# A change to a kernel

A Trainium2 kernel in Tile for eight cores. Each change is traced through the code before it is run; then its result is given, and at the end why.

## The inputs

From the reference program:

~~~python
kernel_name = 'mk_xattn_ffn_d1_seqx_r2_e02f20'
~~~

The reference program's inputs, by name, type and shape, before any split over the cores:

~~~text
x: bfloat16 [4, 1024, 1024]
ctx_512: bfloat16 [4, 1024, 256]
L0_xattn_W0: bfloat16 [8, 256, 128]
L0_xattn_a_self0: bfloat16 [8, 128]
L0_xattn_a_neigh0: bfloat16 [8, 128]
L0_xattn_b0: bfloat16 [8, 128]
L0_xattn_W1: bfloat16 [8, 1024, 128]
L0_xattn_a_self1: bfloat16 [8, 128]
L0_xattn_a_neigh1: bfloat16 [8, 128]
L0_xattn_b1: bfloat16 [8, 128]
L0_ffn_Wr: bfloat16 [1024, 1]
L0_ffn_br: bfloat16 [1]
L0_ffn_W1: bfloat16 [1024, 4096]
L0_ffn_b1: bfloat16 [4096]
L0_ffn_W2: bfloat16 [4096, 1024]
L0_ffn_b2: bfloat16 [1024]
~~~

## The kernel

This version passes the check below.

~~~python
from contextlib import ExitStack
import numpy as np
from concourse import bass, mybir
from concourse.libnrt import PhysicalAddress, logical_to_physical_core_id, get_dma_mask_from_physical
from concourse.masks import make_identity
BF16 = mybir.dt.bfloat16
F32 = mybir.dt.float32
I32 = mybir.dt.int32
ALU = mybir.AluOpType
AF = mybir.ActivationFunctionType
AX = mybir.AxisListType
ET = mybir.EngineType
NARMS = 256
P = 128
D = 1024
EPS = 1e-5
MASK = 1e10
def input_shard_spec():
    return {}
def route(arm, rank):
    lg = arm.logical - arm.logical % 8 + rank
    ph = logical_to_physical_core_id(lg, arm.node_id_4 & 1, trn_type="TRN2")
    pa = PhysicalAddress.from_phys(ph)
    return dict(pid=pa.pnc, routing_id=pa.rid, dma_engine_mask=get_dma_mask_from_physical(arm.pa.phys, ph))
def kernel(tc, ins, outs):
    nc = tc.nc
    out_rows = outs[0][:, :, :].flatten_outer_dims()
    x8 = ins["x"][:, :, :].rearrange("b (h n) d -> (b h) n d", h=2)
    ctx8 = ins["ctx_512"][:, :, :].rearrange("b (h n) d -> (b h) n d", h=2)
    tab = np.zeros((8, P, 12), np.float32)
    for c in range(8):
        for t in range(4):
            n = c * 512 + t * 128 + np.arange(P)
            tab[c, :, t] = n // 64
            tab[c, :, 4 + t] = n % 64
        tab[c, :, 8] = 0.5 if c % 2 else -0.5
    tab_d = nc.inline_tensor(tab, name="core_table")
    with tc.sbuf_pool(name="shared", bufs=1) as sh, tc.sbuf_pool(name="wts", bufs=1) as wp, \
            tc.sbuf_pool(name="work", bufs=1) as sb, tc.psum_pool(name="ps", bufs=1) as pp:
        f_rem = sh.tile([P, 4, D], BF16, name="f_rem")
        l_rem = sh.tile([P, 4], F32, name="l_rem")
        fx_rem = sh.tile([P, D + 8], BF16, name="fx_rem")
        r_rem = sh.tile([P, D], BF16, name="r_rem")
        rbox = sh.tile([P, 3, D + 2], BF16, name="rbox")
        inbox = [nc.dram_tensor(f"inbox{t}", [7, P, D], BF16) for t in range(4)]
        def psum(shape, dtype=F32):
            return pp.tile(shape, dtype, name="acc", tag="acc", bufs=4)
        pid = nc.sync.partition_id()
        half = pid % 2
        opid = nc.s_assert_within(pid + 1 - half * 2, 0, 7)
        stack = ExitStack()
        ep = stack.enter_context(tc.sbuf_pool(name="early", bufs=1))
        x_sb = sb.tile([P, 4, D], BF16, name="x_sb")
        def load_x(a, b):
            for k in range(2):
                nc.sync.dma_start(
                    out=x_sb[:, a:b, k * 512:(k + 1) * 512],
                    in_=x8[bass.ds(pid, 1), a * P:b * P, bass.ds((half if k == 0 else 1 - half) * 512, 512)].rearrange("c (t p) d -> p (c t) d", p=P))
        ctx_sb = ep.tile([P, 8, 256], BF16, name="ctx_sb")
        w0_sb = ep.tile([P, 2, D], BF16, name="w0_sb")
        b0_sb = wp.tile([1, D], BF16, name="b0_sb")
        b1_sb = wp.tile([1, D], BF16, name="b1_sb")
        w1_sb = wp.tile([P, 8, 8, 128], BF16, name="w1_sb")
        w1_in = ins["L0_xattn_W1"][:, :, :].rearrange("h (p k) o -> p h (k o)", k=8)
        load_x(0, 1)
        load_x(1, 2)
        for k, i in ((0, pid), (1, opid)):
            nc.sync.dma_start(out=ctx_sb[:, 4 * k:4 * k + 4, :], in_=ctx8[bass.ds(i, 1), :, :].rearrange("c (t p) f -> p (c t) f", p=P))
        load_x(2, 4)
        for j in range(2):
            nc.sync.dma_start(out=w0_sb[:, j].rearrange("p (h o) -> p h o", h=8),
                              in_=ins["L0_xattn_W0"][:, :, :].rearrange("h (p j) o -> j p h o", j=2)[j])
        nc.sync.dma_start(out=b0_sb[:], in_=ins["L0_xattn_b0"][:, :].rearrange("h o -> (h o)").unsqueeze(0))
        for h in range(0, 8, 4):
            nc.sync.dma_start(out=w1_sb[:, h:h + 4].rearrange("p h k o -> p h (k o)"), in_=w1_in[:, h:h + 4])
        nc.sync.dma_start(out=b1_sb[:], in_=ins["L0_xattn_b1"][:, :].rearrange("h o -> (h o)").unsqueeze(0))
        tab_sb = wp.tile([P, 12], F32, name="tab_sb")
        nc.sync.dma_start(out=tab_sb[:], in_=tab_d[bass.ds(pid, 1), :, :].rearrange("c p f -> p (c f)"))
        wr_sb = wp.tile([P, D], BF16, name="wr_sb")
        nc.sync.dma_start(out=wr_sb[:], in_=ins["L0_ffn_Wr"][:, :].rearrange("d o -> (d o)").partition_broadcast(P))
        br_sb = wp.tile([P, 1], BF16, name="br_sb")
        nc.sync.dma_start(out=br_sb[:], in_=ins["L0_ffn_br"][:].partition_broadcast(P))
        b2_sb = wp.tile([1, D], BF16, name="b2_sb")
        nc.sync.dma_start(out=b2_sb[:], in_=ins["L0_ffn_b2"][:].unsqueeze(0))
        fb1_sb = wp.tile([16, P], BF16, name="fb1_sb")
        nc.sync.dma_start(out=fb1_sb[:], in_=ins["L0_ffn_b1"][bass.ds(half * 2048, 2048)].rearrange("(i p) -> i p", p=P))
        wf1 = wp.tile([P, 8, 2048], BF16, name="wf1")
        wf1_in = ins["L0_ffn_W1"][:, bass.ds(half * 2048, 2048)].rearrange("(k p) f -> p k f", p=P)
        wf2 = wp.tile([P, 16, D], BF16, name="wf2")
        wf2_in = ins["L0_ffn_W2"][bass.ds(half * 2048, 2048), :].rearrange("(k p) f -> p k f", p=P)
        def load_ffn(i, after):
            for dst, src, n in ((wf1, wf1_in, 2), (wf2, wf2_in, 4)):
                sl = slice(i * n, (i + 1) * n)
                nc.vector.tensor_copy(out=dst[0:1, sl, 0:1], in_=after[0:1, 0:1].unsqueeze(1).broadcast_to([1, n, 1]))
                nc.sync.dma_start(out=dst[:, sl, :], in_=src[:, sl, :])
        ident = wp.tile([P, P], BF16, name="ident")
        make_identity(nc, ident[:])
        ones_row = wp.tile([1, P], BF16, name="ones_row")
        nc.gpsimd.memset(ones_row[:], 1.0)
        mhalf = wp.tile([P, 1], F32, name="mhalf")
        nc.gpsimd.memset(mhalf[:], -0.5)
        ident32 = wp.tile([P, P], F32, name="ident32")
        make_identity(nc, ident32[:])
        ones32 = wp.tile([P, P], F32, name="ones32")
        nc.gpsimd.memset(ones32[:], 1.0)
        iota_s = wp.tile([P, P], F32, name="iota_s")
        nc.gpsimd.iota(iota_s[:], pattern=[[1, P]], base=0, channel_multiplier=0, allow_small_or_imprecise_dtypes=True)
        tie = wp.tile([P, 4, 512], BF16, name="tie")
        nc.gpsimd.memset(tie[:], -0.5)
        nc.gpsimd.affine_select(out=tie[:], in_=tie[:], pattern=[[-128, 4], [1, 512]], compare_op=ALU.is_ge,
                                fill=0.5, base=0, channel_multiplier=-1)
        dpid = nc.vector.partition_id()
        dhalf = dpid % 2
        with tc.collective(replica_groups=[list(range(8))], sems=12,
                           shared_outs=[f_rem[:], l_rem[:], fx_rem[:], r_rem[:], rbox[:]] + [i[:, :, :] for i in inbox]) as cc:
            s_f, s_in, (s_l, s_fx, s_r, s_rb) = cc.sems[0:4], cc.sems[4:8], cc.sems[8:12]
            def swap(dst, src, sem):
                for arm in tc.SwitchCoreId([ET.Pool], n=NARMS):
                    cc.remote_dma(dst, src, remote_sem=sem, **route(arm, (arm.logical % 8) ^ 1))
                cc.wait_inc(sem, 16, acquire=[dst])
            at = sb.tile([P, 8, 512], BF16, name="at")
            f_own = sb.tile([P, 4, D], BF16, name="f_own")
            mv = wp.tile([P, 4, 2], F32, name="mv")
            mx = wp.tile([P, 4], F32, name="mx")
            sc = wp.tile([P, 4], F32, name="sc")
            ex, den, ca, hT = ([None] * 4 for _ in range(4))
            def mask(t):
                xt = x_sb[:, t, :]
                tt = slice(t, t + 1)
                st = sb.tile([P, 2, 6], F32, name="st", bufs=2)
                for c in range(2):
                    nc.vector.bn_stats(out=st[:, c, :], in_=xt[:, c * 512:(c + 1) * 512])
                nc.vector.bn_aggr(out=mv[:, t, :], in_=st[:].rearrange("p a b -> p (a b)"))
                nc.vector.tensor_scalar(out=sc[:, tt], in0=mv[:, t, 1:2], scalar1=EPS, scalar2=None, op0=ALU.add)
                nc.gpsimd.tensor_tensor(out=sc[:, tt], in0=sc[:, tt], in1=mhalf[:], op=ALU.pow)
                m1 = ep.tile([P, 512], BF16, name="m1", bufs=2)
                nc.vector.tensor_tensor(out=m1[:], in0=xt[:, 0:512], in1=xt[:, 512:1024], op=ALU.max)
                nc.vector.tensor_tensor(out=m1[:, 0:256], in0=m1[:, 0:256], in1=m1[:, 256:512], op=ALU.max)
                nc.vector.tensor_reduce(out=mx[:, tt], in_=m1[:, 0:256], axis=AX.X, op=ALU.max)
                dd = ep.tile([P, D], BF16, name="dd", bufs=2)
                nc.vector.tensor_scalar(out=dd[:], in0=xt, scalar1=mx[:, tt], scalar2=MASK, op0=ALU.subtract, op1=ALU.mult)
                ex[t] = ep.tile([P, D], BF16, name="ex", bufs=2)
                den[t] = sb.tile([P, 1], F32, name="den", bufs=2)
                nc.scalar.activation(out=ex[t][:], in_=dd[:], func=AF.Exp, scale=sc[:, tt], accum_out=den[t][:])
            def spread(t):
                nc.vector.reciprocal(out=den[t][:], in_=den[t][:])
                dgn = sb.tile([P, P], BF16, name="dgn", bufs=2)
                nc.vector.tensor_scalar(out=dgn[:], in0=ident[:], scalar1=den[t][:], scalar2=None, op0=ALU.mult)
                at_ps = psum([P, 8, P])
                for j in range(8):
                    nc.tensor.matmul(at_ps[:, j, :], lhsT=ex[t][:, j * P:(j + 1) * P], rhs=dgn[:], start=True, stop=True)
                nc.scalar.copy(out=at[:, :, t * P:(t + 1) * P], in_=at_ps[:])
            def gather_ctx(t):
                c_ps = psum([P, 2, P])
                for f in range(2):
                    for j in range(8):
                        nc.tensor.matmul(c_ps[:, f, :], lhsT=ctx_sb[:, j, f::2], rhs=at[:, j, t * P:(t + 1) * P], start=j == 0, stop=j == 7)
                ca[t] = ep.tile([P, 2, P], BF16, name="ca", bufs=2)
                nc.scalar.copy(out=ca[t][:], in_=c_ps[:])
            def hidden(t):
                z_ps = psum([P, 8, P])
                for k in range(8):
                    nc.tensor.matmul(z_ps[:, k, :], lhsT=b0_sb[:, k::8], rhs=ones_row[:], start=True, stop=False)
                    for f in range(2):
                        nc.tensor.matmul(z_ps[:, k, :], lhsT=w0_sb[:, f, k::8], rhs=ca[t][:, f, :], start=False, stop=f == 1)
                hT[t] = ep.tile([P, 8, P], BF16, name="hT", bufs=2)
                for c in range(2):
                    ks = slice(4 * c, 4 * c + 4)
                    zf = z_ps[:, ks, :].rearrange("p k n -> p (k n)")
                    e0 = sb.tile([P, 512], F32, name="e0h", bufs=3)
                    nc.scalar.activation(out=e0[:], in_=zf, func=AF.Exp)
                    nc.vector.tensor_scalar(out=e0[:], in0=e0[:], scalar1=1.0, scalar2=-1.0, op0=ALU.min, op1=ALU.add)
                    nc.vector.tensor_tensor(out=hT[t][:, ks, :].rearrange("p k n -> p (k n)"), in0=zf, in1=e0[:], op=ALU.max)
            def feat(t):
                f_ps = psum([P, D])
                for c in range(2):
                    cs = slice(c * 512, (c + 1) * 512)
                    for k in range(8):
                        nc.tensor.matmul(f_ps[:, cs], lhsT=hT[t][:, k, :], rhs=w1_sb[:, 4 * c:4 * c + 4, k, :], start=k == 0, stop=k == 7)
                nc.scalar.copy(out=f_own[:, t, :], in_=f_ps[:])
            def send_feat(t):
                swap(f_rem[:, t, :], f_own[:, t, :], s_f[t])
                load_ffn(t, f_own[:, t, :])
            mask(0)
            mask(1)
            spread(0)
            gather_ctx(0)
            mask(2)
            spread(1)
            hidden(0)
            gather_ctx(1)
            mask(3)
            spread(2)
            feat(0)
            hidden(1)
            gather_ctx(2)
            spread(3)
            send_feat(0)
            feat(1)
            hidden(2)
            gather_ctx(3)
            send_feat(1)
            feat(2)
            hidden(3)
            send_feat(2)
            feat(3)
            send_feat(3)
            stack.close()
            lp = stack.enter_context(tc.sbuf_pool(name="late", bufs=1, reuse_waits="tile"))
            y_sb = lp.tile([P, 4, D], BF16, name="y_sb")
            base = lp.tile([P, 4, D], BF16, name="base")
            lg = lp.tile([P, 4], F32, name="lg")
            acc = lp.tile([P, 4, 8], F32, name="sums")
            swr = lp.tile([P, 2], F32, name="swr")
            junk2 = lp.tile([P, D], BF16, name="junk2", bufs=1)
            nc.vector.tensor_scalar(out=junk2[:], in0=wr_sb[:], scalar1=1.0, scalar2=0.0, op0=ALU.mult, op1=ALU.add, accum_out=swr[:, 0:1])
            nm = lp.tile([P, 4], F32, name="nm")
            vs = lp.tile([P, 4], F32, name="vs")
            rs = lp.tile([P, 4], F32, name="rs")
            bsc = lp.tile([P, 4], F32, name="bsc")
            bbi = lp.tile([P, 4], F32, name="bbi")
            z1 = [None] * 4
            def z1_part(t, src, j0):
                for c in range(2):
                    cs = slice(c * 512, (c + 1) * 512)
                    if j0 == 0:
                        nc.tensor.matmul(z1[t][:, cs], lhsT=ones_row[:], rhs=b1_sb[:, cs], start=True, stop=False)
                    for j in range(4):
                        nc.tensor.matmul(z1[t][:, cs], lhsT=at[:, j0 + j, t * P:(t + 1) * P], rhs=src[:, j, cs],
                                         start=False, stop=j0 + j == 7)
            def tail(t):
                tt = slice(t, t + 1)
                e1 = sb.tile([P, D], F32, name="e0", bufs=2)
                x1 = lp.tile([P, D], F32, name="x1", bufs=2)
                junk = lp.tile([P, D], BF16, name="junk", bufs=2)
                for c in range(2):
                    cs = slice(c * 512, (c + 1) * 512)
                    nc.scalar.activation(out=e1[:, cs], in_=z1[t][:, cs], func=AF.Exp)
                    nc.vector.scalar_tensor_tensor(out=e1[:, cs], in0=e1[:, cs], scalar=1.0,
                                                   in1=x_sb[:, t, bass.ds((dhalf if c == 0 else 1 - dhalf) * 512, 512)], op0=ALU.min, op1=ALU.add)
                    nc.vector.scalar_tensor_tensor(out=x1[:, cs], in0=z1[t][:, cs], scalar=0.0, in1=e1[:, cs], op0=ALU.max, op1=ALU.add,
                                                   accum_out=acc[:, t, c:c + 1])
                    nc.scalar.activation(out=junk[:, cs], in_=x1[:, cs], func=AF.Square, accum_out=acc[:, t, 2 + c:3 + c])
                nc.vector.tensor_scalar(out=nm[:, tt], in0=acc[:, t, 0:1], scalar1=acc[:, t, 1:2], scalar2=-1.0 / D, op0=ALU.add, op1=ALU.mult)
                nc.vector.scalar_tensor_tensor(out=junk2[:], in0=x1[:], scalar=1.0, in1=wr_sb[:], op0=ALU.mult, op1=ALU.mult,
                                               accum_out=acc[:, t, 4:5])
                nc.vector.tensor_tensor(out=vs[:, tt], in0=acc[:, t, 2:3], in1=acc[:, t, 3:4], op=ALU.add)
                nc.vector.tensor_tensor(out=acc[:, t, 5:6], in0=nm[:, tt], in1=nm[:, tt], op=ALU.mult)
                nc.vector.scalar_tensor_tensor(out=vs[:, tt], in0=vs[:, tt], scalar=1.0 / D, in1=acc[:, t, 5:6], op0=ALU.mult, op1=ALU.subtract)
                nc.vector.tensor_scalar(out=rs[:, tt], in0=vs[:, tt], scalar1=0.0, scalar2=EPS, op0=ALU.max, op1=ALU.add)
                nc.gpsimd.tensor_tensor(out=rs[:, tt], in0=rs[:, tt], in1=mhalf[:], op=ALU.pow)
                nc.vector.scalar_tensor_tensor(out=acc[:, t, 6:7], in0=nm[:, tt], scalar=swr[:, 0:1], in1=acc[:, t, 4:5], op0=ALU.mult, op1=ALU.add)
                nc.vector.scalar_tensor_tensor(out=lg[:, tt], in0=acc[:, t, 6:7], scalar=rs[:, tt], in1=br_sb[:], op0=ALU.mult, op1=ALU.add)
                nc.vector.tensor_scalar(out=bsc[:, tt], in0=rs[:, tt], scalar1=1.0, scalar2=None, op0=ALU.add)
                nc.vector.tensor_scalar(out=bbi[:, tt], in0=nm[:, tt], scalar1=rs[:, tt], scalar2=-1.0, op0=ALU.mult, op1=ALU.add)
                nc.vector.tensor_scalar(out=y_sb[:, t, :], in0=x1[:], scalar1=nm[:, tt], scalar2=rs[:, tt], op0=ALU.add, op1=ALU.mult)
                nc.scalar.activation(out=base[:, t, :], in_=x1[:], func=AF.Identity, scale=bsc[:, tt], bias=bbi[:, tt])
            def ship_base(t):
                rows = out_rows.rearrange("(s t p) d -> t s p d", t=4, p=P)
                for arm in tc.SwitchCoreId([ET.Pool], n=NARMS):
                    r = arm.logical % 8
                    if r == 0:
                        cc.wait_inc(s_in[t], 3 * 16 + 4 * 8, acquire=[inbox[t][:, :, :]])
                    else:
                        cc.remote_dma(inbox[t][r - 1], base[:, t, :], remote_sem=s_in[t], **route(arm, 0))
                for arm in tc.SwitchCoreId([ET.SP], n=NARMS):
                    if arm.logical % 8 == 0:
                        nc.sync.dma_start(out=rows[t, 0], in_=base[:, t, :])
                        nc.sync.dma_start(out=rows[t, 1:8], in_=inbox[t][:, :, :])
            for t in range(4):
                z1[t] = psum([P, D])
                z1_part(t, f_own, 0)
                if t == 1:
                    z1_part(0, f_rem, 4)
                    tail(0)
                    z1_part(1, f_rem, 4)
                    tail(1)
                    ship_base(0)
                    ship_base(1)
                elif t > 1:
                    z1_part(t, f_rem, 4)
                    tail(t)
                    if t == 2:
                        ship_base(2)
            swap(l_rem[:], lg[:], s_l)
            ship_base(3)
            nlg = lp.tile([P, 4], F32, name="nlg")
            nc.vector.tensor_scalar(out=nlg[:], in0=lg[:], scalar1=-1.0, scalar2=None, op0=ALU.mult)
            lrow = psum([P, D])
            sg = lp.tile([P, 2, 4], F32, name="sg")
            q = lp.tile([P, 2, 4], F32, name="q")
            for i, src in enumerate((lg, l_rem)):
                hc = slice(i * 512, (i + 1) * 512)
                dg = lp.tile([P, 4, P], F32, name="dg", bufs=1)
                nc.vector.tensor_tensor(out=dg[:], in0=ident32[:].unsqueeze(1).broadcast_to([P, 4, P]),
                                        in1=src[:].unsqueeze(2).broadcast_to([P, 4, P]), op=ALU.mult)
                nc.tensor.matmul(lrow[:, hc], lhsT=ones32[:], rhs=dg[:].rearrange("p a b -> p (a b)"), start=True, stop=True)
                for t in range(4):
                    tt = slice(t, t + 1)
                    junk = lp.tile([P, D], BF16, name="junk", bufs=2)
                    nc.scalar.activation(out=junk[:, 0:512], in_=lrow[:, hc], func=AF.Sign, bias=nlg[:, tt], accum_out=sg[:, i, tt])
                    if i == 0:
                        nc.vector.scalar_tensor_tensor(out=junk2[:, 0:512], in0=lrow[:, hc], scalar=lg[:, tt], in1=tie[:, t, :],
                                                       op0=ALU.is_equal, op1=ALU.mult, accum_out=q[:, i, tt])
                    else:
                        nc.vector.tensor_scalar(out=junk2[:, 512:1024], in0=lrow[:, hc], scalar1=lg[:, tt], scalar2=0.0,
                                                op0=ALU.is_equal, op1=ALU.add, accum_out=q[:, i, tt])
            rk = lp.tile([P, 4], F32, name="rk")
            nc.vector.tensor_scalar(out=rk[:], in0=sg[:, 0, :], scalar1=0.5, scalar2=512.0, op0=ALU.mult, op1=ALU.add)
            nc.vector.tensor_tensor(out=rk[:], in0=rk[:], in1=q[:, 0, :], op=ALU.add)
            nc.vector.scalar_tensor_tensor(out=rk[:], in0=sg[:, 1, :], scalar=0.5, in1=rk[:], op0=ALU.mult, op1=ALU.add)
            nc.vector.scalar_tensor_tensor(out=rk[:], in0=q[:, 1, :], scalar=tab_sb[:, 8:9], in1=rk[:], op0=ALU.mult, op1=ALU.add)
            sel = lp.tile([P, 4, P], BF16, name="sel")
            for t in range(4):
                nc.vector.tensor_scalar(out=sel[:, t, :], in0=iota_s[:], scalar1=rk[:, t:t + 1], scalar2=None, op0=ALU.is_equal)
            fx_own = lp.tile([P, D + 8], BF16, name="fx_own")
            fx_ps = psum([P, 8, P])
            for k in range(8):
                for t in range(4):
                    nc.tensor.matmul(fx_ps[:, k, :], lhsT=y_sb[:, t, k * P:(k + 1) * P], rhs=sel[:, t, :], start=t == 0, stop=t == 3)
            lmax = lp.tile([P, 1], F32, name="lmax")
            nc.vector.tensor_reduce(out=lmax[:], in_=lrow[:], axis=AX.X, op=ALU.max)
            nc.vector.tensor_scalar(out=lmax[:], in0=lmax[:], scalar1=-1.0, scalar2=None, op0=ALU.mult)
            en = lp.tile([P, 4], F32, name="en")
            nc.scalar.activation(out=en[:], in_=lg[:], func=AF.Exp, bias=lmax[:])
            cols4 = lp.tile([P, 4, 4], BF16, name="cols4")
            nc.vector.tensor_copy(out=cols4[:, :, 0], in_=en[:])
            nc.vector.tensor_tensor(out=cols4[:, :, 1], in0=en[:], in1=cols4[:, :, 0], op=ALU.subtract)
            nc.vector.tensor_copy(out=cols4[:, :, 2], in_=tab_sb[:, 0:4])
            nc.vector.tensor_copy(out=cols4[:, :, 3], in_=tab_sb[:, 4:8])
            sc_ps = psum([P, 4])
            for t in range(4):
                nc.tensor.matmul(sc_ps[:], lhsT=sel[:, t, :], rhs=cols4[:, t, :], start=t == 0, stop=t == 3)
            nc.vector.tensor_copy(out=fx_own[:, D:D + 8].bitcast(F32), in_=sc_ps[:])
            nc.scalar.copy(out=fx_own[:, 512:1024], in_=fx_ps[:, 4:8, :].rearrange("p a b -> p (a b)"))
            nc.vector.tensor_copy(out=fx_own[:, 0:512], in_=fx_ps[:, 0:4, :].rearrange("p a b -> p (a b)"))
            swap(fx_rem[:], fx_own[:], s_fx)
            b_ps = psum([P, D])
            for c in range(2):
                cs = slice(c * 512, (c + 1) * 512)
                for t in range(4):
                    nc.tensor.matmul(b_ps[:, cs], lhsT=sel[:, t, :], rhs=base[:, t, cs], start=t == 0, stop=t == 3)
            bs = lp.tile([P, D], F32, name="bs")
            nc.vector.tensor_copy(out=bs[:], in_=b_ps[:])
            fb1_ps = psum([P, 16], BF16)
            nc.tensor.transpose(out=fb1_ps[:], in_=fb1_sb[:], identity=ident[0:16, 0:16])
            fb1 = lp.tile([P, 16], F32, name="fb1")
            nc.vector.tensor_copy(out=fb1[:], in_=fb1_ps[:])
            b2h = lp.tile([1, D], BF16, name="b2h")
            nc.vector.tensor_scalar(out=b2h[:], in0=b2_sb[:], scalar1=0.5, scalar2=None, op0=ALU.mult)
            fx = lp.tile([P, 8, P], BF16, name="fx")
            nc.vector.tensor_tensor(out=fx[:].rearrange("p a b -> p (a b)"), in0=fx_own[:, 0:D], in1=fx_rem[:, 0:D], op=ALU.add)
            hid = lp.tile([P, 16, P], BF16, name="hid")
            o_ps = psum([P, D])
            for c in range(2):
                cs = slice(c * 512, (c + 1) * 512)
                nc.tensor.matmul(o_ps[:, cs], lhsT=ones_row[:], rhs=b2h[:, cs], start=True, stop=False)
            for g in range(2):
                g_ps = psum([P, 8, P])
                for q8 in range(8):
                    i = g * 8 + q8
                    for k in range(8):
                        nc.tensor.matmul(g_ps[:, q8, :], lhsT=wf1[:, k, i * P:(i + 1) * P], rhs=fx[:, k, :], start=k == 0, stop=k == 7)
                    nc.scalar.activation(out=hid[:, i, :], in_=g_ps[:, q8, :], func=AF.Gelu, bias=fb1[:, i:i + 1])
            scs = lp.tile([P, 4], F32, name="scs")
            nc.vector.tensor_tensor(out=scs[:], in0=fx_own[:, D:D + 8].bitcast(F32), in1=fx_rem[:, D:D + 8].bitcast(F32), op=ALU.add)
            es = lp.tile([P, 1], F32, name="es")
            nc.vector.tensor_tensor(out=es[:], in0=scs[:, 0:1], in1=scs[:, 1:2], op=ALU.add)
            tot_ps = psum([P, 1])
            nc.tensor.matmul(tot_ps[:], lhsT=ones32[:], rhs=es[:], start=True, stop=True)
            rw = lp.tile([P, 1], F32, name="rw")
            nc.vector.reciprocal(out=rw[:], in_=tot_ps[:])
            nc.vector.tensor_tensor(out=rw[:], in0=rw[:], in1=es[:], op=ALU.mult)
            r_sum = lp.tile([P, D + 2], BF16, name="r_sum")
            nc.vector.scalar_tensor_tensor(out=r_sum[:, D:D + 2].bitcast(I32), in0=scs[:, 2:3], scalar=64.0, in1=scs[:, 3:4],
                                           op0=ALU.mult, op1=ALU.add)
            for i in range(16):
                for c in range(2):
                    cs = slice(c * 512, (c + 1) * 512)
                    nc.tensor.matmul(o_ps[:, cs], lhsT=hid[:, i, :], rhs=wf2[:, i, cs], start=False, stop=i == 15)
            r_own = lp.tile([P, D], BF16, name="r_own")
            nc.vector.scalar_tensor_tensor(out=r_own[:], in0=o_ps[:], scalar=rw[:], in1=bs[:], op0=ALU.mult, op1=ALU.add)
            swap(r_rem[:], r_own[:], s_r)
            nc.vector.tensor_tensor(out=r_sum[:, 0:D], in0=r_own[:], in1=r_rem[:], op=ALU.add)
            for arm in tc.SwitchCoreId([ET.Pool], n=NARMS):
                r = arm.logical % 8
                if r == 0:
                    done = []
                    def scatter(rows):
                        one = nc.gpsimd.indirect_dma_start(
                            out=out_rows, out_offset=bass.IndirectOffsetOnAxis(ap=rows[:, D:D + 2].bitcast(I32), axis=0),
                            in_=rows[:, 0:D], in_offset=None, bounds_check=4095, oob_is_err=False)
                        for d in done:
                            tc.declare_no_dep(one.ins, d, reason="disjoint rows")
                        done.append(one.ins)
                    scatter(r_sum[:])
                    cc.wait_inc(s_rb, 16 + 2 * 8, acquire=[rbox[:]])
                    for b in range(3):
                        scatter(rbox[:, b, :])
                elif r % 2 == 0:
                    cc.remote_dma(rbox[:, r // 2 - 1, :], r_sum[:], remote_sem=s_rb, **route(arm, 0))
            stack.close()
~~~

## The check

Each version is built for the chip and then run in the instruction-level simulator with its race detector on. The run must end, and the outputs must be finite and agree with the reference within bounds. A version can fail by a data race, a semaphore race, a deadlock, NaN or inf, wrong values, a read of memory that it has not written, or a refusal by the build. The simulator fills memory that was never written with NaN and refuses most reads of bytes that still belong to an earlier tile. Tile gives a tile its slot at its first write; tiles of one tag take their slots in the order in which the code first writes them, while other ready work may be reordered; a deadlock over slots is found when the kernel is built.

## Change 1, to the kernel above

~~~diff
--- before.py
+++ after.py
@@ -33,13 +33,13 @@
             n = c * 512 + t * 128 + np.arange(P)
             tab[c, :, t] = n // 64
             tab[c, :, 4 + t] = n % 64
-        tab[c, :, 8] = 0.5 if c % 2 else -0.5
+        tab[c, :, 8:10] = (0.6 * 2.0 ** -23, 1e-30) if c % 2 else 0.0
     tab_d = nc.inline_tensor(tab, name="core_table")
     with tc.sbuf_pool(name="shared", bufs=1) as sh, tc.sbuf_pool(name="wts", bufs=1) as wp, \
             tc.sbuf_pool(name="work", bufs=1) as sb, tc.psum_pool(name="ps", bufs=1) as pp:
         f_rem = sh.tile([P, 4, D], BF16, name="f_rem")
         l_rem = sh.tile([P, 4], F32, name="l_rem")
-        fx_rem = sh.tile([P, D + 8], BF16, name="fx_rem")
+        fx_rem = sh.tile([P, D + 10], BF16, name="fx_rem")
         r_rem = sh.tile([P, D], BF16, name="r_rem")
         rbox = sh.tile([P, 3, D + 2], BF16, name="rbox")
         inbox = [nc.dram_tensor(f"inbox{t}", [7, P, D], BF16) for t in range(4)]
@@ -58,8 +58,8 @@
                     in_=x8[bass.ds(pid, 1), a * P:b * P, bass.ds((half if k == 0 else 1 - half) * 512, 512)].rearrange("c (t p) d -> p (c t) d", p=P))
         ctx_sb = ep.tile([P, 8, 256], BF16, name="ctx_sb")
         w0_sb = ep.tile([P, 2, D], BF16, name="w0_sb")
-        b0_sb = wp.tile([1, D], BF16, name="b0_sb")
-        b1_sb = wp.tile([1, D], BF16, name="b1_sb")
+        b0_sb = ep.tile([P, 8], BF16, name="b0_sb")
+        b1_sb = ep.tile([P, D], BF16, name="b1_sb")
         w1_sb = wp.tile([P, 8, 8, 128], BF16, name="w1_sb")
         w1_in = ins["L0_xattn_W1"][:, :, :].rearrange("h (p k) o -> p h (k o)", k=8)
         load_x(0, 1)
@@ -70,10 +70,10 @@
         for j in range(2):
             nc.sync.dma_start(out=w0_sb[:, j].rearrange("p (h o) -> p h o", h=8),
                               in_=ins["L0_xattn_W0"][:, :, :].rearrange("h (p j) o -> j p h o", j=2)[j])
-        nc.sync.dma_start(out=b0_sb[:], in_=ins["L0_xattn_b0"][:, :].rearrange("h o -> (h o)").unsqueeze(0))
+        nc.sync.dma_start(out=b0_sb[:], in_=ins["L0_xattn_b0"][:, :].rearrange("h o -> (h o)").rearrange("(p k) -> p k", k=8))
         for h in range(0, 8, 4):
             nc.sync.dma_start(out=w1_sb[:, h:h + 4].rearrange("p h k o -> p h (k o)"), in_=w1_in[:, h:h + 4])
-        nc.sync.dma_start(out=b1_sb[:], in_=ins["L0_xattn_b1"][:, :].rearrange("h o -> (h o)").unsqueeze(0))
+        nc.sync.dma_start(out=b1_sb[:], in_=ins["L0_xattn_b1"][:, :].rearrange("h o -> (h o)").partition_broadcast(P))
         tab_sb = wp.tile([P, 12], F32, name="tab_sb")
         nc.sync.dma_start(out=tab_sb[:], in_=tab_d[bass.ds(pid, 1), :, :].rearrange("c p f -> p (c f)"))
         wr_sb = wp.tile([P, D], BF16, name="wr_sb")
@@ -97,18 +97,19 @@
         make_identity(nc, ident[:])
         ones_row = wp.tile([1, P], BF16, name="ones_row")
         nc.gpsimd.memset(ones_row[:], 1.0)
-        mhalf = wp.tile([P, 1], F32, name="mhalf")
-        nc.gpsimd.memset(mhalf[:], -0.5)
-        ident32 = wp.tile([P, P], F32, name="ident32")
-        make_identity(nc, ident32[:])
-        ones32 = wp.tile([P, P], F32, name="ones32")
-        nc.gpsimd.memset(ones32[:], 1.0)
-        iota_s = wp.tile([P, P], F32, name="iota_s")
-        nc.gpsimd.iota(iota_s[:], pattern=[[1, P]], base=0, channel_multiplier=0, allow_small_or_imprecise_dtypes=True)
-        tie = wp.tile([P, 4, 512], BF16, name="tie")
-        nc.gpsimd.memset(tie[:], -0.5)
-        nc.gpsimd.affine_select(out=tie[:], in_=tie[:], pattern=[[-128, 4], [1, 512]], compare_op=ALU.is_ge,
-                                fill=0.5, base=0, channel_multiplier=-1)
+        diag8 = ep.tile([8, 8, P], BF16, name="diag8")
+        nc.gpsimd.memset(diag8[:], 1.0)
+        nc.gpsimd.affine_select(out=diag8[:], in_=diag8[:], pattern=[[1, 8], [0, P]], compare_op=ALU.is_equal,
+                                fill=0.0, base=0, channel_multiplier=-1)
+        warm = wp.tile([P, 512], BF16, name="warm")
+        nc.vector.memset(warm[:], 0.0)
+        tiny = wp.tile([P, 1], F32, name="tiny")
+        nc.scalar.activation(out=tiny[:], in_=warm[:, 0:1], func=AF.Exp)
+        def keep_warm(n, src=None):
+            w_ps = psum([P, 512])
+            for _ in range(n):
+                nc.tensor.matmul(w_ps[:], lhsT=warm[:, 0:P], rhs=warm[:] if src is None else src, start=True, stop=True)
+        keep_warm(20)
         dpid = nc.vector.partition_id()
         dhalf = dpid % 2
         with tc.collective(replica_groups=[list(range(8))], sems=12,
@@ -129,12 +130,11 @@
                 tt = slice(t, t + 1)
                 st = sb.tile([P, 2, 6], F32, name="st", bufs=2)
                 for c in range(2):
-                    nc.vector.bn_stats(out=st[:, c, :], in_=xt[:, c * 512:(c + 1) * 512])
+                    tc.keep_in_program_order(nc.vector.bn_stats(out=st[:, c, :], in_=xt[:, c * 512:(c + 1) * 512]))
                 nc.vector.bn_aggr(out=mv[:, t, :], in_=st[:].rearrange("p a b -> p (a b)"))
-                nc.vector.tensor_scalar(out=sc[:, tt], in0=mv[:, t, 1:2], scalar1=EPS, scalar2=None, op0=ALU.add)
-                nc.gpsimd.tensor_tensor(out=sc[:, tt], in0=sc[:, tt], in1=mhalf[:], op=ALU.pow)
+                nc.gpsimd.tensor_scalar(out=sc[:, tt], in0=mv[:, t, 1:2], scalar1=EPS, scalar2=-0.5, op0=ALU.add, op1=ALU.pow)
                 m1 = ep.tile([P, 512], BF16, name="m1", bufs=2)
-                nc.vector.tensor_tensor(out=m1[:], in0=xt[:, 0:512], in1=xt[:, 512:1024], op=ALU.max)
+                tc.keep_in_program_order(nc.vector.tensor_tensor(out=m1[:], in0=xt[:, 0:512], in1=xt[:, 512:1024], op=ALU.max))
                 nc.vector.tensor_tensor(out=m1[:, 0:256], in0=m1[:, 0:256], in1=m1[:, 256:512], op=ALU.max)
                 nc.vector.tensor_reduce(out=mx[:, tt], in_=m1[:, 0:256], axis=AX.X, op=ALU.max)
                 dd = ep.tile([P, D], BF16, name="dd", bufs=2)
@@ -159,10 +159,13 @@
                 nc.scalar.copy(out=ca[t][:], in_=c_ps[:])
             def hidden(t):
                 z_ps = psum([P, 8, P])
-                for k in range(8):
-                    nc.tensor.matmul(z_ps[:, k, :], lhsT=b0_sb[:, k::8], rhs=ones_row[:], start=True, stop=False)
-                    for f in range(2):
-                        nc.tensor.matmul(z_ps[:, k, :], lhsT=w0_sb[:, f, k::8], rhs=ca[t][:, f, :], start=False, stop=f == 1)
+                for c in range(2):
+                    ks = slice(4 * c, 4 * c + 4)
+                    nc.tensor.matmul(z_ps[:, ks, :].rearrange("p k n -> p (k n)"), lhsT=b0_t[:], rhs=diag8[:, ks, :].rearrange("c k n -> c (k n)"),
+                                     start=True, stop=False)
+                    for k in range(4 * c, 4 * c + 4):
+                        for f in range(2):
+                            nc.tensor.matmul(z_ps[:, k, :], lhsT=w0_sb[:, f, k::8], rhs=ca[t][:, f, :], start=False, stop=k % 4 == 3 and f == 1)
                 hT[t] = ep.tile([P, 8, P], BF16, name="hT", bufs=2)
                 for c in range(2):
                     ks = slice(4 * c, 4 * c + 4)
@@ -177,12 +180,16 @@
                     cs = slice(c * 512, (c + 1) * 512)
                     for k in range(8):
                         nc.tensor.matmul(f_ps[:, cs], lhsT=hT[t][:, k, :], rhs=w1_sb[:, 4 * c:4 * c + 4, k, :], start=k == 0, stop=k == 7)
-                nc.scalar.copy(out=f_own[:, t, :], in_=f_ps[:])
+                nc.vector.tensor_tensor(out=f_own[:, t, :], in0=f_ps[:], in1=b1_sb[:], op=ALU.add)
             def send_feat(t):
                 swap(f_rem[:, t, :], f_own[:, t, :], s_f[t])
                 load_ffn(t, f_own[:, t, :])
             mask(0)
             mask(1)
+            b0_ps = psum([8, P], BF16)
+            nc.tensor.transpose(out=b0_ps[:], in_=b0_sb[:], identity=ident[:])
+            b0_t = ep.tile([8, P], BF16, name="b0_t")
+            nc.vector.tensor_copy(out=b0_t[:], in_=b0_ps[:])
             spread(0)
             gather_ctx(0)
             mask(2)
@@ -205,6 +212,16 @@
             send_feat(2)
             feat(3)
             send_feat(3)
+            ident32 = wp.tile([P, P], F32, name="ident32")
+            make_identity(nc, ident32[:])
+            ones32 = wp.tile([P, P], F32, name="ones32")
+            nc.gpsimd.memset(ones32[:], 1.0)
+            iota_s = wp.tile([P, P], F32, name="iota_s")
+            nc.gpsimd.iota(iota_s[:], pattern=[[1, P]], base=0, channel_multiplier=0, allow_small_or_imprecise_dtypes=True)
+            tie = wp.tile([P, 4, 512], BF16, name="tie")
+            nc.gpsimd.memset(tie[:], -0.5)
+            nc.gpsimd.affine_select(out=tie[:], in_=tie[:], pattern=[[-128, 4], [1, 512]], compare_op=ALU.is_ge,
+                                    fill=0.5, base=0, channel_multiplier=-1)
             stack.close()
             lp = stack.enter_context(tc.sbuf_pool(name="late", bufs=1, reuse_waits="tile"))
             y_sb = lp.tile([P, 4, D], BF16, name="y_sb")
@@ -220,14 +237,12 @@
             bsc = lp.tile([P, 4], F32, name="bsc")
             bbi = lp.tile([P, 4], F32, name="bbi")
             z1 = [None] * 4
-            def z1_part(t, src, j0):
-                for c in range(2):
+            def z1_part(t, src, j0, halves):
+                for c in halves:
                     cs = slice(c * 512, (c + 1) * 512)
-                    if j0 == 0:
-                        nc.tensor.matmul(z1[t][:, cs], lhsT=ones_row[:], rhs=b1_sb[:, cs], start=True, stop=False)
                     for j in range(4):
                         nc.tensor.matmul(z1[t][:, cs], lhsT=at[:, j0 + j, t * P:(t + 1) * P], rhs=src[:, j, cs],
-                                         start=False, stop=j0 + j == 7)
+                                         start=j0 + j == 0, stop=j0 + j == 7)
             def tail(t):
                 tt = slice(t, t + 1)
                 e1 = sb.tile([P, D], F32, name="e0", bufs=2)
@@ -241,16 +256,16 @@
                     nc.vector.scalar_tensor_tensor(out=x1[:, cs], in0=z1[t][:, cs], scalar=0.0, in1=e1[:, cs], op0=ALU.max, op1=ALU.add,
                                                    accum_out=acc[:, t, c:c + 1])
                     nc.scalar.activation(out=junk[:, cs], in_=x1[:, cs], func=AF.Square, accum_out=acc[:, t, 2 + c:3 + c])
+                    nc.vector.scalar_tensor_tensor(out=junk2[:, cs], in0=x1[:, cs], scalar=1.0, in1=wr_sb[:, cs], op0=ALU.mult, op1=ALU.mult,
+                                                   accum_out=acc[:, t, 4 + c:5 + c])
                 nc.vector.tensor_scalar(out=nm[:, tt], in0=acc[:, t, 0:1], scalar1=acc[:, t, 1:2], scalar2=-1.0 / D, op0=ALU.add, op1=ALU.mult)
-                nc.vector.scalar_tensor_tensor(out=junk2[:], in0=x1[:], scalar=1.0, in1=wr_sb[:], op0=ALU.mult, op1=ALU.mult,
-                                               accum_out=acc[:, t, 4:5])
+                nc.vector.tensor_tensor(out=acc[:, t, 6:7], in0=nm[:, tt], in1=nm[:, tt], op=ALU.mult)
                 nc.vector.tensor_tensor(out=vs[:, tt], in0=acc[:, t, 2:3], in1=acc[:, t, 3:4], op=ALU.add)
-                nc.vector.tensor_tensor(out=acc[:, t, 5:6], in0=nm[:, tt], in1=nm[:, tt], op=ALU.mult)
-                nc.vector.scalar_tensor_tensor(out=vs[:, tt], in0=vs[:, tt], scalar=1.0 / D, in1=acc[:, t, 5:6], op0=ALU.mult, op1=ALU.subtract)
-                nc.vector.tensor_scalar(out=rs[:, tt], in0=vs[:, tt], scalar1=0.0, scalar2=EPS, op0=ALU.max, op1=ALU.add)
-                nc.gpsimd.tensor_tensor(out=rs[:, tt], in0=rs[:, tt], in1=mhalf[:], op=ALU.pow)
-                nc.vector.scalar_tensor_tensor(out=acc[:, t, 6:7], in0=nm[:, tt], scalar=swr[:, 0:1], in1=acc[:, t, 4:5], op0=ALU.mult, op1=ALU.add)
-                nc.vector.scalar_tensor_tensor(out=lg[:, tt], in0=acc[:, t, 6:7], scalar=rs[:, tt], in1=br_sb[:], op0=ALU.mult, op1=ALU.add)
+                nc.vector.scalar_tensor_tensor(out=vs[:, tt], in0=vs[:, tt], scalar=1.0 / D, in1=acc[:, t, 6:7], op0=ALU.mult, op1=ALU.subtract)
+                nc.gpsimd.tensor_scalar(out=rs[:, tt], in0=vs[:, tt], scalar1=EPS, scalar2=-0.5, op0=ALU.add, op1=ALU.pow)
+                nc.vector.tensor_tensor(out=acc[:, t, 7:8], in0=acc[:, t, 4:5], in1=acc[:, t, 5:6], op=ALU.add)
+                nc.vector.scalar_tensor_tensor(out=acc[:, t, 7:8], in0=nm[:, tt], scalar=swr[:, 0:1], in1=acc[:, t, 7:8], op0=ALU.mult, op1=ALU.add)
+                nc.vector.scalar_tensor_tensor(out=lg[:, tt], in0=acc[:, t, 7:8], scalar=rs[:, tt], in1=br_sb[:], op0=ALU.mult, op1=ALU.add)
                 nc.vector.tensor_scalar(out=bsc[:, tt], in0=rs[:, tt], scalar1=1.0, scalar2=None, op0=ALU.add)
                 nc.vector.tensor_scalar(out=bbi[:, tt], in0=nm[:, tt], scalar1=rs[:, tt], scalar2=-1.0, op0=ALU.mult, op1=ALU.add)
                 nc.vector.tensor_scalar(out=y_sb[:, t, :], in0=x1[:], scalar1=nm[:, tt], scalar2=rs[:, tt], op0=ALU.add, op1=ALU.mult)
@@ -267,74 +282,82 @@
                     if arm.logical % 8 == 0:
                         nc.sync.dma_start(out=rows[t, 0], in_=base[:, t, :])
                         nc.sync.dma_start(out=rows[t, 1:8], in_=inbox[t][:, :, :])
-            for t in range(4):
+            for t in range(2):
                 z1[t] = psum([P, D])
-                z1_part(t, f_own, 0)
-                if t == 1:
-                    z1_part(0, f_rem, 4)
-                    tail(0)
-                    z1_part(1, f_rem, 4)
-                    tail(1)
-                    ship_base(0)
-                    ship_base(1)
-                elif t > 1:
-                    z1_part(t, f_rem, 4)
-                    tail(t)
-                    if t == 2:
-                        ship_base(2)
+                z1_part(t, f_own, 0, (0, 1))
+            z1_part(0, f_rem, 4, (0, 1))
+            tail(0)
+            z1_part(1, f_rem, 4, (0, 1))
+            tail(1)
+            z1[2] = psum([P, D])
+            z1_part(2, f_own, 0, (0, 1))
+            z1_part(2, f_rem, 4, (0, 1))
+            tail(2)
+            ship_base(0)
+            z1[3] = psum([P, D])
+            for c in range(2):
+                z1_part(3, f_own, 0, (c,))
+                z1_part(3, f_rem, 4, (c,))
+            tail(3)
             swap(l_rem[:], lg[:], s_l)
-            ship_base(3)
             nlg = lp.tile([P, 4], F32, name="nlg")
             nc.vector.tensor_scalar(out=nlg[:], in0=lg[:], scalar1=-1.0, scalar2=None, op0=ALU.mult)
-            lrow = psum([P, D])
-            sg = lp.tile([P, 2, 4], F32, name="sg")
+            lgq = lp.tile([P, 4], F32, name="lgq")
+            nc.vector.tensor_scalar(out=lgq[:], in0=lg[:], scalar1=0.0, scalar2=tab_sb[:, 8:9], op0=ALU.abs_max, op1=ALU.mult)
+            nc.vector.scalar_tensor_tensor(out=lgq[:], in0=lg[:], scalar=tab_sb[:, 9:10], in1=lgq[:], op0=ALU.subtract, op1=ALU.subtract)
+            sg = lp.tile([P, 4], F32, name="sg")
             q = lp.tile([P, 2, 4], F32, name="q")
-            for i, src in enumerate((lg, l_rem)):
-                hc = slice(i * 512, (i + 1) * 512)
-                dg = lp.tile([P, 4, P], F32, name="dg", bufs=1)
+            def logit_row(src, name):
+                dg = lp.tile([P, 4, P], F32, name=name)
                 nc.vector.tensor_tensor(out=dg[:], in0=ident32[:].unsqueeze(1).broadcast_to([P, 4, P]),
                                         in1=src[:].unsqueeze(2).broadcast_to([P, 4, P]), op=ALU.mult)
-                nc.tensor.matmul(lrow[:, hc], lhsT=ones32[:], rhs=dg[:].rearrange("p a b -> p (a b)"), start=True, stop=True)
-                for t in range(4):
-                    tt = slice(t, t + 1)
-                    junk = lp.tile([P, D], BF16, name="junk", bufs=2)
-                    nc.scalar.activation(out=junk[:, 0:512], in_=lrow[:, hc], func=AF.Sign, bias=nlg[:, tt], accum_out=sg[:, i, tt])
-                    if i == 0:
-                        nc.vector.scalar_tensor_tensor(out=junk2[:, 0:512], in0=lrow[:, hc], scalar=lg[:, tt], in1=tie[:, t, :],
-                                                       op0=ALU.is_equal, op1=ALU.mult, accum_out=q[:, i, tt])
-                    else:
-                        nc.vector.tensor_scalar(out=junk2[:, 512:1024], in0=lrow[:, hc], scalar1=lg[:, tt], scalar2=0.0,
-                                                op0=ALU.is_equal, op1=ALU.add, accum_out=q[:, i, tt])
+                row = psum([P, 512])
+                nc.tensor.matmul(row[:], lhsT=ones32[:], rhs=dg[:].rearrange("p a b -> p (a b)"), start=True, stop=True)
+                return row
+            row = logit_row(lg, "dg0")
+            row_sb = lp.tile([P, 512], F32, name="row_sb")
+            nc.scalar.copy(out=row_sb[:], in_=row[:])
+            for t in range(4):
+                tt = slice(t, t + 1)
+                junk = lp.tile([P, D], BF16, name="junk", bufs=2)
+                nc.scalar.activation(out=junk[:, 0:512], in_=row[:], func=AF.Sign, bias=nlg[:, tt], accum_out=sg[:, tt])
+                nc.vector.scalar_tensor_tensor(out=junk2[:, 0:512], in0=row_sb[:], scalar=lg[:, tt], in1=tie[:, t, :],
+                                               op0=ALU.is_equal, op1=ALU.mult, accum_out=q[:, 0, tt])
+            cols5 = lp.tile([P, 4, 5], BF16, name="cols5")
+            left = lp.tile([P, 4], F32, name="left")
+            nc.vector.tensor_copy(out=cols5[:, :, 0], in_=lg[:])
+            nc.vector.tensor_tensor(out=left[:], in0=lg[:], in1=cols5[:, :, 0], op=ALU.subtract)
+            nc.vector.tensor_copy(out=cols5[:, :, 1], in_=left[:])
+            nc.vector.tensor_tensor(out=cols5[:, :, 2], in0=left[:], in1=cols5[:, :, 1], op=ALU.subtract)
+            nc.vector.tensor_copy(out=cols5[:, :, 3], in_=tab_sb[:, 0:4])
+            nc.vector.tensor_copy(out=cols5[:, :, 4], in_=tab_sb[:, 4:8])
             rk = lp.tile([P, 4], F32, name="rk")
-            nc.vector.tensor_scalar(out=rk[:], in0=sg[:, 0, :], scalar1=0.5, scalar2=512.0, op0=ALU.mult, op1=ALU.add)
+            nc.vector.tensor_scalar(out=rk[:], in0=sg[:], scalar1=0.5, scalar2=256.0, op0=ALU.mult, op1=ALU.add)
             nc.vector.tensor_tensor(out=rk[:], in0=rk[:], in1=q[:, 0, :], op=ALU.add)
-            nc.vector.scalar_tensor_tensor(out=rk[:], in0=sg[:, 1, :], scalar=0.5, in1=rk[:], op0=ALU.mult, op1=ALU.add)
-            nc.vector.scalar_tensor_tensor(out=rk[:], in0=q[:, 1, :], scalar=tab_sb[:, 8:9], in1=rk[:], op0=ALU.mult, op1=ALU.add)
+            row = logit_row(l_rem, "dg1")
+            keep_warm(6)
             sel = lp.tile([P, 4, P], BF16, name="sel")
             for t in range(4):
-                nc.vector.tensor_scalar(out=sel[:, t, :], in0=iota_s[:], scalar1=rk[:, t:t + 1], scalar2=None, op0=ALU.is_equal)
-            fx_own = lp.tile([P, D + 8], BF16, name="fx_own")
+                tt = slice(t, t + 1)
+                nc.vector.tensor_scalar(out=junk2[:, 512:1024], in0=row[:], scalar1=lgq[:, tt], scalar2=0.0,
+                                        op0=ALU.is_gt, op1=ALU.add, accum_out=q[:, 1, tt])
+                nc.vector.tensor_scalar(out=sel[:, t, :], in0=iota_s[:], scalar1=q[:, 1, tt], scalar2=rk[:, tt],
+                                        op0=ALU.subtract, op1=ALU.is_equal)
+            ship_base(1)
+            fx_own = lp.tile([P, D + 10], BF16, name="fx_own")
+            sc_ps = psum([P, 5])
+            for t in range(4):
+                nc.tensor.matmul(sc_ps[:], lhsT=sel[:, t, :], rhs=cols5[:, t, :], start=t == 0, stop=t == 3)
             fx_ps = psum([P, 8, P])
             for k in range(8):
                 for t in range(4):
                     nc.tensor.matmul(fx_ps[:, k, :], lhsT=y_sb[:, t, k * P:(k + 1) * P], rhs=sel[:, t, :], start=t == 0, stop=t == 3)
-            lmax = lp.tile([P, 1], F32, name="lmax")
-            nc.vector.tensor_reduce(out=lmax[:], in_=lrow[:], axis=AX.X, op=ALU.max)
-            nc.vector.tensor_scalar(out=lmax[:], in0=lmax[:], scalar1=-1.0, scalar2=None, op0=ALU.mult)
-            en = lp.tile([P, 4], F32, name="en")
-            nc.scalar.activation(out=en[:], in_=lg[:], func=AF.Exp, bias=lmax[:])
-            cols4 = lp.tile([P, 4, 4], BF16, name="cols4")
-            nc.vector.tensor_copy(out=cols4[:, :, 0], in_=en[:])
-            nc.vector.tensor_tensor(out=cols4[:, :, 1], in0=en[:], in1=cols4[:, :, 0], op=ALU.subtract)
-            nc.vector.tensor_copy(out=cols4[:, :, 2], in_=tab_sb[:, 0:4])
-            nc.vector.tensor_copy(out=cols4[:, :, 3], in_=tab_sb[:, 4:8])
-            sc_ps = psum([P, 4])
-            for t in range(4):
-                nc.tensor.matmul(sc_ps[:], lhsT=sel[:, t, :], rhs=cols4[:, t, :], start=t == 0, stop=t == 3)
-            nc.vector.tensor_copy(out=fx_own[:, D:D + 8].bitcast(F32), in_=sc_ps[:])
+            nc.vector.tensor_copy(out=fx_own[:, D:D + 10].bitcast(F32), in_=sc_ps[:])
             nc.scalar.copy(out=fx_own[:, 512:1024], in_=fx_ps[:, 4:8, :].rearrange("p a b -> p (a b)"))
             nc.vector.tensor_copy(out=fx_own[:, 0:512], in_=fx_ps[:, 0:4, :].rearrange("p a b -> p (a b)"))
             swap(fx_rem[:], fx_own[:], s_fx)
+            ship_base(2)
+            ship_base(3)
             b_ps = psum([P, D])
             for c in range(2):
                 cs = slice(c * 512, (c + 1) * 512)
@@ -350,6 +373,24 @@
             nc.vector.tensor_scalar(out=b2h[:], in0=b2_sb[:], scalar1=0.5, scalar2=None, op0=ALU.mult)
             fx = lp.tile([P, 8, P], BF16, name="fx")
             nc.vector.tensor_tensor(out=fx[:].rearrange("p a b -> p (a b)"), in0=fx_own[:, 0:D], in1=fx_rem[:, 0:D], op=ALU.add)
+            scs = lp.tile([P, 5], F32, name="scs")
+            nc.vector.tensor_tensor(out=scs[:], in0=fx_own[:, D:D + 10].bitcast(F32), in1=fx_rem[:, D:D + 10].bitcast(F32), op=ALU.add)
+            ls = lp.tile([P, 1], F32, name="ls")
+            nc.vector.tensor_scalar(out=ls[:], in0=scs[:, 0:1], scalar1=scs[:, 1:2], scalar2=scs[:, 2:3], op0=ALU.add, op1=ALU.add)
+            top_ps = psum([P, 1])
+            nc.tensor.matmul(top_ps[:], lhsT=ones32[0:1, :], rhs=ls[0:1, :], start=True, stop=True)
+            ntop = lp.tile([P, 1], F32, name="ntop")
+            nc.vector.tensor_scalar(out=ntop[:], in0=top_ps[:], scalar1=-1.0, scalar2=None, op0=ALU.mult)
+            es = lp.tile([P, 1], F32, name="es")
+            nc.scalar.activation(out=es[:], in_=ls[:], func=AF.Exp, bias=ntop[:])
+            tot_ps = psum([P, 1])
+            nc.tensor.matmul(tot_ps[:], lhsT=ones32[:], rhs=es[:], start=True, stop=True)
+            rw = lp.tile([P, 1], F32, name="rw")
+            nc.vector.reciprocal(out=rw[:], in_=tot_ps[:])
+            nc.vector.tensor_tensor(out=rw[:], in0=rw[:], in1=es[:], op=ALU.mult)
+            r_sum = lp.tile([P, D + 2], BF16, name="r_sum")
+            nc.vector.scalar_tensor_tensor(out=r_sum[:, D:D + 2].bitcast(I32), in0=scs[:, 3:4], scalar=64.0, in1=scs[:, 4:5],
+                                           op0=ALU.mult, op1=ALU.add)
             hid = lp.tile([P, 16, P], BF16, name="hid")
             o_ps = psum([P, D])
             for c in range(2):
@@ -362,18 +403,6 @@
                     for k in range(8):
                         nc.tensor.matmul(g_ps[:, q8, :], lhsT=wf1[:, k, i * P:(i + 1) * P], rhs=fx[:, k, :], start=k == 0, stop=k == 7)
                     nc.scalar.activation(out=hid[:, i, :], in_=g_ps[:, q8, :], func=AF.Gelu, bias=fb1[:, i:i + 1])
-            scs = lp.tile([P, 4], F32, name="scs")
-            nc.vector.tensor_tensor(out=scs[:], in0=fx_own[:, D:D + 8].bitcast(F32), in1=fx_rem[:, D:D + 8].bitcast(F32), op=ALU.add)
-            es = lp.tile([P, 1], F32, name="es")
-            nc.vector.tensor_tensor(out=es[:], in0=scs[:, 0:1], in1=scs[:, 1:2], op=ALU.add)
-            tot_ps = psum([P, 1])
-            nc.tensor.matmul(tot_ps[:], lhsT=ones32[:], rhs=es[:], start=True, stop=True)
-            rw = lp.tile([P, 1], F32, name="rw")
-            nc.vector.reciprocal(out=rw[:], in_=tot_ps[:])
-            nc.vector.tensor_tensor(out=rw[:], in0=rw[:], in1=es[:], op=ALU.mult)
-            r_sum = lp.tile([P, D + 2], BF16, name="r_sum")
-            nc.vector.scalar_tensor_tensor(out=r_sum[:, D:D + 2].bitcast(I32), in0=scs[:, 2:3], scalar=64.0, in1=scs[:, 3:4],
-                                           op0=ALU.mult, op1=ALU.add)
             for i in range(16):
                 for c in range(2):
                     cs = slice(c * 512, (c + 1) * 512)
~~~

### Trace

1. The hunks, in order.
 - `tab` columns 8:10 now hold a pair on odd cores and 0.0 on even ones. `fx_rem` grows to D+10.
 - `b0_sb` becomes [P, 8] and `b1_sb` [P, D]; both move to `ep`, and their loads change.
 - `mhalf` goes. `ident32`, `ones32`, `iota_s` and `tie` move after `send_feat(3)`. `diag8`, `warm`, `tiny` and `keep_warm(20)` are new, the last on PSUM tag `acc`.
 - `mask` gets `keep_in_program_order` and a GpSimd add/pow.
 - `hidden` puts its bias in with one matmul per bank. `feat` adds `b1_sb` on VectorE. `b0_ps` and `b0_t` are new.
 - `z1_part` takes halves and loses its bias. `tail` splits the router sum over `acc` columns 4 and 5.
 - The z1 loop is unrolled and the `ship_base` calls are moved.
 - Ranking uses `lgq`, `row` and `row_sb`; logits travel as three bf16 pieces in `cols5`.
 - Softmax over the selected logits moves before the FFN.

2. The hidden bias. `b0_sb[p,k]` is b0[8p+k]. The transpose gives `b0_t[c,p]` = b0[8p+c], with shapes [128,8] to [8,128] and bf16 on both sides. `diag8[c,k,n]` keeps 1.0 where k-c is 0. The matmul therefore gives out[p,(k,n)] = b0[8p+k], which is what `lhsT=b0_sb[:, k::8]` gave. All bytes of `b0_t` are written before `hidden(0)`, and the closure resolves the name by then.

3. Do the bank flags hold? Four k times 128 fp32 columns make 2 KiB, one bank. For c=0 the bias matmul has `start=True` over all 512 columns and sets every bit. The eight following matmuls (k=0..3, f=0,1) have `start=False` and add. For c=1 the second bank behaves the same way. Only k%4==3, f=1, the last matmul of each bank, carries `stop`; the Trainium skill's PSUM page says that on hardware `last_mm` has no observable effect and a synchronised mid-group read is allowed. Sums are right.

4. Moving b1. `z1` was at·f + b1; now f_own carries b1 on each core, and f_rem carries the partner's. The 1024 weights of one row, j 0..3 with `f_own` and 4..7 with `f_rem`, sum to 1 after `dgn`, so the bias appears once, up to bf16 rounding. `z1_part` uses `start=j0 + j == 0`: j0=0, j=0 starts each bank and j0=4, j=3 stops it. For t=3 the halves run one after the other in separate banks. `b1_sb` is read last in `feat(3)`, before `stack.close()`.

5. Operands of `mask` and `tail`. `nc.gpsimd.tensor_scalar` reads `mv` and `vs`, both SBUF, so GpSimd touches no PSUM. `mhalf` has no reader left. Does dropping the clamp at 0 invite NaN? The base must fall below -1e-5 first; x1 is a 1024-wide row holding a residual input, with variance far above rounding error. `acc` columns: 0,1 sums, 2,3 squares, 4,5 router halves, 6 the squared mean, 7 the router total; each is written before it is read, and the width is 8.

6. Ranking on own rows. Sum of signs is greater minus less. Rank should be greater + ties before. 0.5·sg + 256 equals greater + half of all ties, self included; `tie` has -0.5 for index ≥ self and +0.5 below. Correction of sign: (greater-less)/2+256 = greater + ties/2, because less = 512-greater-ties. Adding 0.5·before - 0.5·(self+after) leaves greater + before. With no ties, the self term is 0.5-0.5=0. Correct, and integral.

7. Ranking against the partner. Even core: `lgq` = lg, so `is_gt` is strict, as the lower half should win ties. Odd core: lg less 0.6·2^-23·|lg|. For mantissa 1.0 that is 0.6 ulp, or 1.2 of the smaller spacing below; near 2.0 it is 1.2 ulp. Either rounds to exactly the next float down, so `is_gt` means ≥. The 1e-30 covers lg=0. `sel` tests iota - q1 == rk, i.e. rank = rk + q1, with F32 pointer scalars of equal dtype.

8. The payload. `cols5` columns 0..2 sum to lg; columns 3,4 are the indices, all below 128 and exact in bf16. D:D+10 bf16 is 20 bytes, five F32, starting at 2048; sender and receiver have equal shapes. `scs[:,3:4]`·64+`scs[:,4:5]` matches the new columns. `ls[0]` is rank 0, the largest logit, broadcast by a K=1 matmul; es is at most 1 and the total at least 1. No overflow.

9. PSUM slots: `acc` has four slots of two banks. `w_ps` has no reader, so it frees after its matmuls. z1[0] and z1[1] are open together, leaving spare slots for z1[2]. Then `row` 0, `row` 1, `w_ps`, `sc_ps`, `fx_ps`: row 0's readers need only lg and constants. Later `b_ps`, `fb1_ps`, `top_ps`, `tot_ps` are each evacuated by VectorE; `o_ps` stays, with `g_ps` twice. At no point do four open tiles wait on a fifth.

10. Can Pool waits close a cycle across cores? Core 0: `ship_base(0)` waits for all base 0 sends, then swap l, `ship_base(1)`, swap fx, ships 2 and 3. Another core sends without waiting in `ship_base`; its swaps need only its partner. Core 1 needs core 0's l send, which follows core 0's wait on base 0, which core 1 sent earlier. Core 0's wait for base 1 needs sends after each pair's l swap; core 1's l swap is met since core 0 sent l first. Semaphores `s_in[t]` keep one wait each and the same increments.

11. PSUM collisions in the new reads: ScalarE reads `row` for Sign while VectorE uses `row_sb`; `fx_ps` is read by halves, bank 0 by VectorE and bank 1 by ScalarE. Tile orders any same-bank pair of two engines within a tile.

12. Space in bytes, padded to 32. Shared: 8192+32+2080+2048+6176=18528. `wts`: w1 16384, wf1 and wf2 65536, wr and b2 4096, `tie` 4096, three 512 tables 1536, `warm` 1024, ident, ones_row, fb1_sb 768, small 224: 93664. `work`: 24576+14336+704=39616. `late`: y and base 16384, x1 8192, junk 4096, junk2 2048, dg0, dg1, row_sb 6144, bs 4096, hid 4096, fx_own, r_sum 4160, b2h, fx, r_own 6144, sel 1024, small about 832: 57216. Total 209024 against about 212,800. It fits, with under 4 KiB spare. `early` is far below `late`.

13. `keep_in_program_order` has no printed definition; program order on VectorE needs nothing issued later, since mask(2)'s `st` and `m1` slots wait only on mask(0). `is_equal` in `affine_select` and `abs_max` are plain compare and ALU members.

14. Weighing: no fault was found on any schedule. The riskiest new access is the partial-column accumulation in `hidden`, closed by the full-bank `start=True` bias matmul; the tightest resource is SBUF, closed by the sum in step 12. The remaining doubt is a builder check on the new operands. The forecast is a pass.

Verdict before the run: it passes the check (chance of passing: 77 in 100).

### Result

The version was refused by the build.

~~~text
AssertionError: tensor_scalar on nc.gpsimd: op0=add and op1=pow must each be one of bypass, add, subtract, mult, max, min, is_equal, is_gt, is_ge, is_le, is_lt, the Pool engine's TENSOR_SCALAR op set (neuron-cc: NCC_IXCG966 "Instruction engine check failed (Pool)"; a bit-vector op pair is a Vector-engine-only form there, NCC_IBIR766). not_equal and the bit-vector ops run on nc.vector.tensor_scalar; divide, pow, mod and abs_max on neither engine's tensor_scalar
~~~

## Trying a fix

The message refuses `op0=add` with `op1=pow` on `nc.gpsimd.tensor_scalar`. The change fused add and power that way twice: for `sc` in `mask` and for `rs` in `tail`. `mask(0)` is issued first, so its line raises the error, and the twin in `tail` would follow. The message also bars `abs_max` from either engine's `tensor_scalar`, which the new `lgq` line uses on VectorE; step 13 passed that operation wrongly. A repair needs allowed instructions with the same values. The passing version added on VectorE and raised with `nc.gpsimd.tensor_tensor` and `mhalf`, so both pairs and the constant return. For the magnitude, `nlg` already holds -lg: the elementwise max of `lg` and `nlg` is |lg|, and a multiply by `tab_sb[:, 8:9]` follows. The new ranking is kept.

~~~diff
--- before.py
+++ after.py
@@ -98,4 +98,6 @@
         ones_row = wp.tile([1, P], BF16, name="ones_row")
         nc.gpsimd.memset(ones_row[:], 1.0)
+        mhalf = wp.tile([P, 1], F32, name="mhalf")
+        nc.gpsimd.memset(mhalf[:], -0.5)
         diag8 = ep.tile([8, 8, P], BF16, name="diag8")
         nc.gpsimd.memset(diag8[:], 1.0)
@@ -133,5 +135,6 @@
                     tc.keep_in_program_order(nc.vector.bn_stats(out=st[:, c, :], in_=xt[:, c * 512:(c + 1) * 512]))
                 nc.vector.bn_aggr(out=mv[:, t, :], in_=st[:].rearrange("p a b -> p (a b)"))
-                nc.gpsimd.tensor_scalar(out=sc[:, tt], in0=mv[:, t, 1:2], scalar1=EPS, scalar2=-0.5, op0=ALU.add, op1=ALU.pow)
+                nc.vector.tensor_scalar(out=sc[:, tt], in0=mv[:, t, 1:2], scalar1=EPS, scalar2=None, op0=ALU.add)
+                nc.gpsimd.tensor_tensor(out=sc[:, tt], in0=sc[:, tt], in1=mhalf[:], op=ALU.pow)
                 m1 = ep.tile([P, 512], BF16, name="m1", bufs=2)
                 tc.keep_in_program_order(nc.vector.tensor_tensor(out=m1[:], in0=xt[:, 0:512], in1=xt[:, 512:1024], op=ALU.max))
@@ -263,5 +266,6 @@
                 nc.vector.tensor_tensor(out=vs[:, tt], in0=acc[:, t, 2:3], in1=acc[:, t, 3:4], op=ALU.add)
                 nc.vector.scalar_tensor_tensor(out=vs[:, tt], in0=vs[:, tt], scalar=1.0 / D, in1=acc[:, t, 6:7], op0=ALU.mult, op1=ALU.subtract)
-                nc.gpsimd.tensor_scalar(out=rs[:, tt], in0=vs[:, tt], scalar1=EPS, scalar2=-0.5, op0=ALU.add, op1=ALU.pow)
+                nc.vector.tensor_scalar(out=rs[:, tt], in0=vs[:, tt], scalar1=0.0, scalar2=EPS, op0=ALU.max, op1=ALU.add)
+                nc.gpsimd.tensor_tensor(out=rs[:, tt], in0=rs[:, tt], in1=mhalf[:], op=ALU.pow)
                 nc.vector.tensor_tensor(out=acc[:, t, 7:8], in0=acc[:, t, 4:5], in1=acc[:, t, 5:6], op=ALU.add)
                 nc.vector.scalar_tensor_tensor(out=acc[:, t, 7:8], in0=nm[:, tt], scalar=swr[:, 0:1], in1=acc[:, t, 7:8], op0=ALU.mult, op1=ALU.add)
@@ -304,5 +308,6 @@
             nc.vector.tensor_scalar(out=nlg[:], in0=lg[:], scalar1=-1.0, scalar2=None, op0=ALU.mult)
             lgq = lp.tile([P, 4], F32, name="lgq")
-            nc.vector.tensor_scalar(out=lgq[:], in0=lg[:], scalar1=0.0, scalar2=tab_sb[:, 8:9], op0=ALU.abs_max, op1=ALU.mult)
+            nc.vector.tensor_tensor(out=lgq[:], in0=lg[:], in1=nlg[:], op=ALU.max)
+            nc.vector.tensor_scalar(out=lgq[:], in0=lgq[:], scalar1=tab_sb[:, 8:9], scalar2=None, op0=ALU.mult)
             nc.vector.scalar_tensor_tensor(out=lgq[:], in0=lg[:], scalar=tab_sb[:, 9:10], in1=lgq[:], op0=ALU.subtract, op1=ALU.subtract)
             sg = lp.tile([P, 4], F32, name="sg")
~~~

Each power is again a GpSimd `tensor_tensor`, a form that the passing version built, and no `pow` or `abs_max` is left in a `tensor_scalar`. The threshold in `lgq` keeps its arithmetic. `mhalf` adds 32 padded bytes to the 209024 of step 12, still below about 212,800. The first refusal came early in `mask(0)`, so later new lines have not been built; a second refusal there or a slot problem is the remaining risk. A pass is more likely. Chance of passing: 80 in 100.

The patched version passed the check.

The pass confirms that every form in the patched version is accepted by the build and that the values stay in bounds; it was not run on a chip. No run tested the `abs_max` hunk alone. The patch cures the fault: accepted instructions replace the illegal ones. It gives up the single-instruction add and power in `mask` and `tail` and the single-instruction absolute value and multiply for `lgq`, and the clamp at 0.0 that the change had dropped returns in `rs`. No other place needs mending.

## Why change 1 failed

Each operation of a `tensor_scalar` must be in the set that the engine accepts for that instruction. The rule comes from the message. What protected these lines before was the form: the power ran as a `tensor_tensor` on `nc.gpsimd` with a constant tile as exponent, the add ran on `nc.vector`, and the ranking took no absolute value.

On a chip. The build refuses this version, so no program exists and nothing reaches a chip.

The trace in hindsight. Step 5 went wrong. It took `nc.gpsimd.tensor_scalar` of `mv` and `vs`, noted "so GpSimd touches no PSUM", and closed on that plus `mhalf` having no reader. Memory was checked; the operation for that engine and instruction was assumed. The diff showed the warning: working code spent an extra instruction and a constant tile to reach `pow`, and the new form appears nowhere in the passing kernel.

Step 13 repeated the error: it called `abs_max` one of the "plain compare and ALU members", although being in `ALU` says nothing of which instruction accepts it. Step 7 used that line's result without testing the operation.

Step 10 has a false premise. It lets `ship_base(0)` hold core 0, so that its l send "follows core 0's wait on base 0". `cc.wait_inc` as called here executes nothing and holds no engine: core 0's later accesses of `inbox[t]`, such as the copy to `rows[t, 1:8]`, wait for the count. The step's conclusion, that no cycle closes there, needs no such wait and stands.

Step 12 claims an SBUF fit with under 4 KiB spare. The patched version keeps that layout plus a small `mhalf` and builds, so space was no fault. Step 5's argument for dropping the clamp is not tested by the patched version, because that version clamps again.

To carry over. When a change gives a `tensor_scalar` a new operation or moves one to another engine, check each of `op0` and `op1` against the set that this instruction accepts on that engine; legality in `tensor_tensor` or membership in `ALU` does not carry over.
